# A change to a kernel

A Trainium2 kernel in Tile for eight cores. Each change is traced through the code before it is run; then its result is given, and at the end why.

## The inputs

From the reference program:

~~~python
kernel_name = 'mk_adj_preln_d1_adj_768_d8fa71'
_drawn_inputs = setup_float32
def setup_float32(seed: int = 0):
    np.random.seed(seed)
    _w = jnp.asarray
    def _rec_inputs():
        import jax
        import jax.numpy as jnp
        _gk = jax.random.key(0)
        x = -0.0004039 + 1 * jax.random.normal(jax.random.fold_in(_gk, 1), (128, 64, 768), jnp.float32)
        _w = (1.0 + jnp.arange(64, dtype=jnp.float32)) ** -0.5
        _w = _w / _w.mean()
        _pij = jnp.clip(0.125 * _w[:, None] * _w[None, :], 0.0, 1.0)
        _a = jax.random.uniform(jax.random.fold_in(_gk, 2), (128, 64, 64)) < _pij
        _af = _a.astype(jnp.float32)
        adj = _af
        return x, adj
    x, adj = _rec_inputs()
    def _L0_gnn_setup():
        import jax, jax.numpy as jnp
        import numpy as np
        B, S, H, L = (32, 512, 768, 2)
        def _layer_norm(z, a, b, eps=0.001):
            mu = jnp.mean(z, axis=-1, keepdims=True)
            sigma = jnp.std(z, axis=-1, keepdims=True, ddof=1)
            return (z - mu) / (sigma + eps) * a + b
        key = jax.random.key(0)
        ks = jax.random.split(key, 6)
        hidden_state = jax.random.normal(ks[0], (B, S, H), dtype=jnp.float32)
        adjacency_matrix = (jax.random.uniform(ks[1], (B, S, S)) < 0.2).astype(jnp.float32)
        W_left = 0.05 * jax.random.normal(ks[2], (L, H, H), dtype=jnp.float32)
        W_right = 0.05 * jax.random.normal(ks[3], (L, H, H), dtype=jnp.float32)
        W_lin = 0.05 * jax.random.normal(ks[4], (L, H, H), dtype=jnp.float32)
        b_lin = jnp.zeros((L, H), dtype=jnp.float32)
        ln_a = jnp.ones((L, H), dtype=jnp.float32)
        ln_b = jnp.zeros((L, H), dtype=jnp.float32)
        return {'hidden_state': hidden_state, 'adjacency_matrix': adjacency_matrix, 'W_left': W_left, 'W_right': W_right, 'W_lin': W_lin, 'b_lin': b_lin, 'ln_a': ln_a, 'ln_b': ln_b}
    _L0_gnn_all = _L0_gnn_setup()
    _L0_gnn_in = {k: v for k, v in _L0_gnn_all.items() if k in ('W_left', 'W_right', 'W_lin', 'b_lin', 'ln_a', 'ln_b', )}
    del _L0_gnn_all
    return {
        "x": x,
        "adj": adj,
        "L0_gnn_W_left": _L0_gnn_in["W_left"],
        "L0_gnn_W_right": _L0_gnn_in["W_right"],
        "L0_gnn_W_lin": _L0_gnn_in["W_lin"],
        "L0_gnn_b_lin": _L0_gnn_in["b_lin"],
        "L0_gnn_ln_a": _L0_gnn_in["ln_a"],
        "L0_gnn_ln_b": _L0_gnn_in["ln_b"],
    }
def setup_float32(seed=0):
    import zlib
    import numpy as np
    out = dict(_drawn_inputs(seed))
    spreads = {'L0_gnn_b_lin': (0.0, 0.1), 'L0_gnn_ln_a': (1.0, 0.2), 'L0_gnn_ln_b': (0.0, 0.1)}
    factors = {}
    for name, (base, spread) in spreads.items():
        noise = np.random.default_rng([zlib.crc32(name.encode()), seed]).standard_normal(out[name].shape)
        drawn = base * np.exp(spread * noise) if base else spread * noise
        out[name] = jnp.asarray(drawn.astype(out[name].dtype))
    for name, factor in factors.items():
        out[name] = (out[name] * factor).astype(out[name].dtype)
    return out
def setup_inputs():
    return {k: jnp.asarray(v).astype(jnp.bfloat16) for k, v in setup_float32(0).items()}
~~~

## The kernel

This version passes the check below.

~~~python
import math
from contextlib import ExitStack
import concourse.tile as tile
from concourse import bass, mybir
from concourse.libnrt import PhysicalAddress, logical_to_physical_core_id
from concourse.masks import make_identity
from concourse.kernels.custom_comms.operand import get_peer_info
FP32 = mybir.dt.float32
BF16 = mybir.dt.bfloat16
ACT = mybir.ActivationFunctionType
ALU = mybir.AluOpType
ENG = mybir.EngineType
P = 128
H = 768
HH = H // 2
C = H // P
S = 64
NT = 8
NARMS = 512
def input_shard_spec():
    return {
        "x": (("core_a", "core_b", "hbm"), None, None),
        "adj": (("core_a", "core_b", "hbm"), None, None),
    }
def _core(arm, rank):
    base = arm.logical - arm.logical % 8
    phys = logical_to_physical_core_id(base + rank, arm.node_id_4, trn_type="TRN2")
    return PhysicalAddress.from_phys(phys, node_id=arm.node_id_4)
def kernel(tc, ins, outs):
    nc = tc.nc
    W_l, W_r, W_n = ins["L0_gnn_W_left"], ins["L0_gnn_W_right"], ins["L0_gnn_W_lin"]
    b_lin, ln_a, ln_b = ins["L0_gnn_b_lin"], ins["L0_gnn_ln_a"], ins["L0_gnn_ln_b"]
    xf = ins["x"].rearrange("g s h -> (g s) h")
    adj = ins["adj"]
    outf = outs[0].rearrange("g s h -> (g s) h")
    inv_t = 1.0 / math.sqrt(H)
    with ExitStack() as es, ExitStack() as l0:
        def pool(name, bufs, stack=es, **k):
            return stack.enter_context(tc.tile_pool(name=name, bufs=bufs, **k))
        const = pool("const", 1)
        wpool = pool("w", 1)
        acts = pool("acts", 1)
        npool = pool("n", 2)
        work = pool("work", 2)
        opool = pool("o", 3)
        tailp = pool("tail", 1)
        small = pool("small", 8)
        spool = pool("sc", 2)
        ps_big = pool("psbig", 3, space=bass.MemoryType.PSUM)
        ps_sc = pool("pssc", 2, space=bass.MemoryType.PSUM)
        w0 = pool("w0", 1, l0)
        z0 = pool("z0", 3, l0)
        xt = [acts.tile([P, H], BF16, name=f"x{t}") for t in range(NT)]
        hlt_ = [acts.tile([P, H + 2], BF16, name=f"hl{i}") for i in range(4)]
        bx = [acts.tile([P, H], BF16, name=f"bx{t}") for t in range(NT)]
        h0 = [w0.tile([P, C, P], BF16, name=f"h0_{t}") for t in range(NT)]
        h1 = [acts.tile([P, C, P], BF16, name=f"h1_{t}") for t in range(NT)]
        wl = [w0.tile([P, C, H], BF16, name="wl0"), wpool.tile([P, C, H], BF16, name="wl1")]
        wr = [w0.tile([P, C, H], BF16, name="wr0"), wpool.tile([P, C, H], BF16, name="wr1")]
        wT = [w0.tile([P, C, H], BF16, name="wT0"), wpool.tile([P, C, H], BF16, name="wT1")]
        def tr_tile():
            return ps_big.tile([P, 16, P], BF16, name="big")
        def load_x(t):
            nc.sync.dma_start(out=xt[t][:], in_=xf[t * P : (t + 1) * P, :])
        def load_w(w, src, l, cs=range(C)):
            for c in cs:
                nc.sync.dma_start(out=w[:, c, :], in_=src[l, c * P : (c + 1) * P, :])
        ident = const.tile([P, P], BF16, name="ident")
        make_identity(nc, ident[:])
        ones = const.tile([1, P], BF16, name="ones")
        nc.vector.memset(ones[:], 1.0)
        wsrc = const.tile([P, 512], BF16, name="wsrc")
        nc.vector.memset(wsrc[:], 0.0)
        mhalf = const.tile([P, 1], FP32, name="mhalf")
        phalf = const.tile([P, 1], FP32, name="phalf")
        nc.vector.memset(mhalf[:], -0.5)
        nc.vector.memset(phalf[:], 0.5)
        a1 = const.tile([P, H], BF16, name="a1")
        b1 = const.tile([P, H], BF16, name="b1")
        adj_n = const.tile([P, NT, S], BF16, name="adj_n")
        adj_c = const.tile([P, NT // 2, 2, S], BF16, name="adj_c")
        blin = [const.tile([P, H], BF16, name=f"blin{l}") for l in range(2)]
        ab = [w0.tile([P, H], BF16, name=f"ab{i}") for i in range(2)]
        load_x(0)
        for k in range(2):
            nc.sync.dma_start_transpose(
                out=wT[0][:, :, k * HH : (k + 1) * HH], in_=W_n[0, k * HH : (k + 1) * HH, :]
            )
            if k == 0:
                load_x(1)
        load_w(wl[0], W_l, 0, range(4))
        nc.sync.dma_start(out=blin[0][:], in_=b_lin[0, :].partition_broadcast(P))
        load_w(wl[0], W_l, 0, range(4, C))
        load_x(2)
        load_x(3)
        load_w(wr[0], W_r, 0)
        nc.sync.dma_start(out=adj_n[:], in_=adj.rearrange("(t g) i j -> (g i) t j", g=2))
        for u in range(2):
            for g in range(2):
                nc.sync.dma_start(
                    out=adj_c[u * S : (u + 1) * S, :, g, :],
                    in_=adj.rearrange("(v u g) i j -> u g i v j", u=2, g=2)[u, g],
                )
        nc.sync.dma_start(out=ab[0][:], in_=ln_a[0, :].partition_broadcast(P))
        nc.sync.dma_start(out=ab[1][:], in_=ln_b[0, :].partition_broadcast(P))
        for t in range(4, NT):
            load_x(t)
        nc.sync.dma_start(out=a1[:], in_=ln_a[1, :].partition_broadcast(P))
        nc.sync.dma_start(out=b1[:], in_=ln_b[1, :].partition_broadcast(P))
        nc.sync.dma_start(out=blin[1][:], in_=b_lin[1, :].partition_broadcast(P))
        pT = [const.tile([P, P], BF16, name=f"pT{i}") for i in range(4)]
        for p in pT:
            nc.gpsimd.memset(p[:], 0.0)
        for q in hlt_:
            nc.gpsimd.memset(q[:, H : H + 1], 1.0)
        mLR = const.tile([P, NT, 2, S], BF16, name="mLR")
        adjT = const.tile([P, NT, S], BF16, name="adjT")
        def prep_masks():
            tp = ps_sc.tile([P, 4, P], BF16, name="sc")
            for v in range(NT // 2):
                nc.tensor.transpose(tp[:, v, :], adj_c[:, v].rearrange("p g j -> p (g j)"), ident[:])
            nc.vector.tensor_copy(adjT[:], tp[:, :4].rearrange("p v (u i) -> p (v u) i", u=2))
            for g in range(2):
                rows = slice(g * S, (g + 1) * S)
                nc.gpsimd.affine_select(
                    out=mLR[rows, :, 0, :], in_=adjT[rows], pattern=[[0, NT], [-1, S]], compare_op=ALU.is_ge,
                    fill=0.0, base=0, channel_multiplier=1,
                )
                nc.gpsimd.affine_select(
                    out=mLR[rows, :, 1, :], in_=adj_n[rows], pattern=[[0, NT], [1, S]], compare_op=ALU.is_gt,
                    fill=0.0, base=0, channel_multiplier=-1,
                )
        def stats(src):
            st = small.tile([P, 2, 6], FP32, name="st")
            mv = small.tile([P, 2], FP32, name="mv")
            for k in range(2):
                nc.vector.bn_stats(st[:, k, :], src[:, k * HH : (k + 1) * HH])
            nc.vector.bn_aggr(mv[:], st[:])
            return mv
        xs = {}
        def x_stats(t):
            mv = stats(xt[t][:])
            ve = small.tile([P, 1], FP32, name="ve")
            nc.vector.tensor_scalar(ve[:], mv[:, 1:2], 1e-5, None, op0=ALU.add)
            rs = small.tile([P, 1], FP32, name="rs")
            nc.gpsimd.tensor_tensor(rs[:], ve[:], mhalf[:], op=ALU.pow)
            xs[t] = (mv, rs)
        def x_z(t):
            mv, rs = xs[t]
            z = z0.tile([P, H], BF16, name="zx")
            nc.vector.tensor_scalar(z[:], xt[t][:], mv[:, 0:1], rs[:], op0=ALU.subtract, op1=ALU.mult)
            xs[t] = z
        def x_tr(t):
            tp = tr_tile()
            for c in range(C):
                nc.tensor.transpose(tp[:, c, :], xs[t][:, c * P : (c + 1) * P], ident[:])
            nc.scalar.activation(h0[t][:], tp[:, :C], ACT.Relu)
        def x_bias(t):
            mv, rs = xs[t]
            nm = small.tile([P, 1], FP32, name="nmx")
            nc.vector.tensor_scalar(nm[:], mv[:, 0:1], rs[:], -1.0, op0=ALU.mult, op1=ALU.mult)
            xs[t] = (nm, rs)
        def x_dma(t):
            nm, rs = xs[t]
            zr = z0.tile([P, H], BF16, name="zr")
            nc.scalar.activation(zr[:], xt[t][:], ACT.Relu, bias=nm[:], scale=rs[:])
            nc.sync.dma_start_transpose(out=h0[t][:], in_=zr[:])
        def halves(ap):
            return ap.rearrange("p (k f) -> p k f", k=2)
        def proj(w, h, dst, ks=(0, 1), ps=None):
            if ps is None:
                ps = ps_big.tile([P, 2, 512], FP32, name="big")
            for hc in range(ks[0] * 3, ks[-1] * 3 + 3):
                o = ps[:, hc // 3, (hc % 3) * P : (hc % 3 + 1) * P]
                for oc in range(C):
                    nc.tensor.matmul(
                        o, lhsT=w[:, oc, hc * P : (hc + 1) * P], rhs=h[:, oc, :],
                        start=(oc == 0), stop=(oc == C - 1),
                    )
            if 1 in ks:
                nc.scalar.copy(halves(dst.rearrange("p c n -> p (c n)")), ps[:, :, :HH])
            return ps
        lps = {}
        def LIh(l, t, k):
            last = l == 1 and t == NT - 1
            if k == 0 or last:
                lps[l, t] = ps_big.tile([P, 2, 512], FP32, name="big")
            ps = lps[l, t]
            h = hsrc[l][t]
            for kc in range(C):
                nc.tensor.matmul(
                    ps[:, k, :HH], lhsT=h[:, kc, :], rhs=wT[l][:, kc, k * HH : (k + 1) * HH],
                    start=(kc == 0), stop=(kc == C - 1 and not last),
                )
            if last:
                nc.tensor.matmul(
                    ps[:, k, :HH], lhsT=ones[:], rhs=blin[l][0:1, k * HH : (k + 1) * HH], start=False, stop=True
                )
            if last:
                q = hlt_[t % 4]
                ks = slice(k * HH, (k + 1) * HH)
                nc.scalar.copy(q[:, ks], ps[:, k, :HH])
                hls[l, t] = q
            elif k == 1:
                q = hlt_[t % 4]
                nc.vector.tensor_tensor(halves(q[:, :H]), ps[:, :, :HH], halves(blin[l][:]), op=ALU.add)
                hls[l, t] = q
        def scores(hs, nns, t0, fill=None):
            n = len(hs)
            ps = ps_sc.tile([P, 2, P], FP32, name="sc")
            for i in range(n):
                for kc in range(C):
                    for g in range(2):
                        r = slice(g * S, (g + 1) * S)
                        nc.tensor.matmul(
                            ps[r, i, :], lhsT=hs[i][:, kc, r], rhs=nns[i][:, :, kc, r],
                            start=(kc == 0), stop=(kc == C - 1),
                        )
            pv = ps[:, :n, :].rearrange("p i (d s) -> p i d s", d=2)
            tb = spool.tile([P, 2, 2, S], FP32, name="tb")
            ta = spool.tile([P, 2, S], FP32, name="ta")
            te = spool.tile([P, 2, S], FP32, name="te")
            ts = slice(t0, t0 + n)
            nc.vector.tensor_tensor(tb[:, :n], pv, mLR[:, ts], op=ALU.mult)
            nc.vector.tensor_tensor(ta[:, :n], tb[:, :n, 0, :], tb[:, :n, 1, :], op=ALU.add)
            nc.scalar.activation(te[:, :n], ta[:, :n], ACT.Exp, scale=inv_t)
            if fill is not None:
                fill()
            for i in range(n):
                for g in range(2):
                    r = slice(g * S, (g + 1) * S)
                    nc.vector.tensor_tensor(pT[(t0 + i) % 4][r, r], te[r, i, :], adjT[r, t0 + i, :], op=ALU.mult)
        def attend(t, hlt):
            ps = ps_big.tile([P, 2, 512], FP32, name="big")
            p = pT[t % 4]
            nc.tensor.matmul(ps[:, 1, : HH + 1], lhsT=p[:], rhs=hlt[:, HH : H + 1], start=True, stop=True)
            nc.tensor.matmul(ps[:, 0, :HH], lhsT=p[:], rhs=hlt[:, :HH], start=True, stop=True)
            r = small.tile([P, 1], FP32, name="r")
            nc.vector.tensor_scalar(r[:], ps[:, 1, HH : HH + 1], 1e-10, None, op0=ALU.add)
            nc.vector.reciprocal(r[:], r[:])
            c = work.tile([P, H], BF16, name="c")
            nc.scalar.activation(halves(c[:]), ps[:, :, :HH], ACT.Identity, scale=r[:])
            return c
        def c_stats(c):
            mv = stats(c[:])
            sd = small.tile([P, 1], FP32, name="sd")
            nc.gpsimd.tensor_tensor(sd[:], mv[:, 1:2], phalf[:], op=ALU.pow)
            return mv, sd
        def inv_den(sd):
            ri = small.tile([P, 1], FP32, name="ri")
            nc.vector.tensor_scalar(ri[:], sd[:], math.sqrt(H / (H - 1.0)), 1e-3, op0=ALU.mult, op1=ALU.add)
            nc.vector.reciprocal(ri[:], ri[:])
            return ri
        zq = {}
        hls = {}
        nn = {}
        hsrc = [h0, h1]
        def LI(l, t):
            LIh(l, t, 0)
            LIh(l, t, 1)
        def NL(l, t):
            nn[l, t] = npool.tile([P, 2, C, P], BF16, name=f"nn{t % 2}")
            proj(wl[l], hsrc[l][t], nn[l, t][:, 0])
        def NLa(l, t):
            nn[l, t] = npool.tile([P, 2, C, P], BF16, name=f"nn{t % 2}")
            return proj(wl[l], hsrc[l][t], nn[l, t][:, 0], (0,))
        def NLb(l, t, ps):
            proj(wl[l], hsrc[l][t], nn[l, t][:, 0], (1,), ps)
        def NR(l, t):
            proj(wr[l], hsrc[l][t], nn[l, t][:, 1])
        def NRh(l, t, k, ps=None):
            return proj(wr[l], hsrc[l][t], nn[l, t][:, 1], (k,), ps)
        def SC(l, *g, fill=None):
            scores([hsrc[l][t] for t in g], [nn[l, t] for t in g], g[0], fill)
        def CT0(*g):
            cs = [attend(t, hls[0, t]) for t in g]
            st = [c_stats(c) for c in cs]
            t1s = []
            for t, c, (mv, sd) in zip(g, cs, st):
                t1 = z0.tile([P, H], BF16, name="t0")
                nc.vector.scalar_tensor_tensor(
                    t1[:], c[:], mv[:, 0:1], ab[0][:], op0=ALU.subtract, op1=ALU.mult
                )
                t1s.append(t1)
            for t, t1, (mv, sd) in zip(g, t1s, st):
                ri = inv_den(sd)
                z = z0.tile([P, H], BF16, name="z")
                nc.vector.scalar_tensor_tensor(z[:], t1[:], ri[:], ab[1][:], op0=ALU.mult, op1=ALU.add)
                zq[t] = z
        def h_tr(t):
            zr = z0.tile([P, H], BF16, name="zr")
            nc.scalar.activation(zr[:], zq[t][:], ACT.Relu)
            nc.sync.dma_start_transpose(out=h1[t][:], in_=zr[:])
        def add_bx(t):
            nc.gpsimd.tensor_tensor(bx[t][:], xt[t][:], b1[:], op=ALU.add)
        def warm(n):
            ps = ps_sc.tile([P, 512], FP32, name="sc")
            for i in range(n):
                nc.tensor.matmul(ps[:], lhsT=ident[:], rhs=wsrc[:], start=True, stop=True)
        with tc.manual_schedule(engines={ENG.PE, ENG.DVE, ENG.Activation, ENG.Pool}):
            x_stats(0)
            x_z(0)
            warm(9)
            x_tr(0)
            warm(2)
            x_stats(1)
            LIh(0, 0, 0)
            x_z(1)
            x_tr(1)
            LIh(0, 0, 1)
            nc.sync.dma_start_transpose(out=wT[1][:], in_=W_n[1, :, :])
            load_w(wl[1], W_l, 1)
            load_w(wr[1], W_r, 1)
            x_stats(2)
            LI(0, 1)
            x_z(2)
            x_stats(3)
            NL(0, 0)
            x_z(3)
            x_tr(2)
            NL(0, 1)
            LI(0, 2)
            prep_masks()
            x_tr(3)
            NR(0, 0)
            x_stats(4)
            x_bias(4)
            x_stats(5)
            x_bias(5)
            NR(0, 1)
            x_dma(4)
            x_dma(5)
            LI(0, 3)
            SC(0, 0, 1)
            for a, b, e, f in ((0, 1, 2, 3), (2, 3, 4, 5), (4, 5, 6, 7)):
                if a == 2:
                    LIh(0, e, 1)
                elif a == 4:
                    LI(0, e)
                NL(0, e)
                CT0(a, b)
                NL(0, f)
                if a == 2:
                    x_dma(6)
                NR(0, e)
                if a == 2:
                    x_dma(7)
                NR(0, f)
                if a > 0:
                    h_tr(a - 2)
                    LI(0, f)
                else:
                    LIh(0, 4, 0)
                SC(0, e, f)
                if a == 0:
                    for t in (6, 7):
                        x_stats(t)
                        x_bias(t)
                else:
                    h_tr(b - 2)
                for t in (a, b):
                    add_bx(t)
            LI(1, 0)
            NL(1, 0)
            CT0(6, 7)
            add_bx(6)
            add_bx(7)
            NL(1, 1)
            h_tr(4)
            NR(1, 0)
            h_tr(5)
            NR(1, 1)
            h_tr(6)
            LI(1, 1)
            h_tr(7)
            l0.close()
            recv = pool("recv", 1).tile([P, NT, 7, H], BF16, name="recv")
            with tc.collective(replica_groups=[list(range(8))], shared_outs=[recv[:]], sems=NT + 4) as cc:
                def exchange(t, parts, sems, nrow):
                    rows = [slice(g * P // nrow, (g + 1) * P // nrow) for g in range(nrow)]
                    pieces = [(o, cs, rs) for o, cs in parts for rs in rows]
                    for arm in tc.SwitchCoreId([ENG.Pool, ENG.SP], n=NARMS):
                        rank = arm.logical % 8
                        if rank == 0:
                            if t == 0:
                                cc.wait_entry_barrier(synchronizes=[])
                            total = sum(
                                get_peer_info(_core(arm, r), arm.pa).peer_dma_mask.bit_count() for r in range(1, 8)
                            )
                            for o, cs in parts:
                                nc.sync.dma_start(out=outf[t * P : (t + 1) * P, cs], in_=o[:])
                            for sem, (o, cs, rs) in zip(sems, pieces):
                                cc.wait_inc(cc.sems[sem], total, acquire=[recv[rs, t, :, cs]])
                                nc.sync.dma_start(
                                    out=outf[NT * P :, cs].rearrange("(r t p) h -> t p r h", r=7, p=P)[t, rs],
                                    in_=recv[rs, t, :, cs],
                                )
                        else:
                            dst = _core(arm, 0)
                            for sem, (o, cs, rs) in zip(sems, pieces):
                                cc.remote_dma(
                                    recv[rs, t, rank - 1, cs], o[rs, :], remote_sem=cc.sems[sem],
                                    pid=dst.pnc, routing_id=dst.rid,
                                    dma_engine_mask=get_peer_info(arm.pa, dst).peer_dma_mask,
                                )
                def send(t, o):
                    if t < 6:
                        exchange(t, [(o, slice(0, H))], [t], 1)
                    else:
                        exchange(t, [(o, slice(0, H))], [6, 7], 2)
                def emit(t, o, v):
                    nc.vector.tensor_tensor(o[:], v[:], xt[t][:], op=ALU.max)
                    send(t, o)
                def CTa(*g):
                    cs = [attend(t, hls[1, t]) for t in g]
                    return [(t, c, *c_stats(c)) for t, c in zip(g, cs)]
                def scale1(t, c, mv, sd):
                    t1 = work.tile([P, H], BF16, name="t1")
                    nc.vector.scalar_tensor_tensor(
                        t1[:], c[:], mv[:, 0:1], a1[:], op0=ALU.subtract, op1=ALU.mult
                    )
                    return t1
                def finish1v(t, t1, sd, ri=None):
                    if ri is None:
                        ri = inv_den(sd)
                    v = work.tile([P, H], BF16, name="v")
                    nc.vector.scalar_tensor_tensor(v[:], t1[:], ri[:], bx[t][:], op0=ALU.mult, op1=ALU.add)
                    return v
                def finish1(t, t1, sd):
                    emit(t, opool.tile([P, H], BF16, name="o"), finish1v(t, t1, sd))
                def put(t, v):
                    emit(t, opool.tile([P, H], BF16, name="o"), v)
                def CTv(t):
                    ((_, c, mv, sd),) = CTa(t)
                    return finish1v(t, scale1(t, c, mv, sd), sd)
                def CT1(*g):
                    for t, c, mv, sd in CTa(*g):
                        finish1(t, scale1(t, c, mv, sd), sd)
                def CTlast(t, mid):
                    ps = [ps_big.tile([P, 2, 512], FP32, name="big") for k in range(2)]
                    p = pT[t % 4]
                    q = hls[1, t]
                    nc.tensor.matmul(ps[0][:, 1, 0:1], lhsT=p[:], rhs=q[:, H : H + 1], start=True, stop=True)
                    nc.tensor.matmul(ps[0][:, 0, :HH], lhsT=p[:], rhs=q[:, :HH], start=True, stop=True)
                    nc.tensor.matmul(ps[1][:, 0, :HH], lhsT=p[:], rhs=q[:, HH:H], start=True, stop=True)
                    r = small.tile([P, 1], FP32, name="r")
                    nc.vector.tensor_scalar(r[:], ps[0][:, 1, 0:1], 1e-10, None, op0=ALU.add)
                    nc.vector.reciprocal(r[:], r[:])
                    mid()
                    c = [tailp.tile([P, HH], BF16, name=f"c_{k}") for k in range(2)]
                    st = small.tile([P, 2, 6], FP32, name="st")
                    mv = small.tile([P, 2], FP32, name="mv")
                    nc.scalar.activation(c[0][:], ps[0][:, 0, :HH], ACT.Identity, scale=r[:])
                    nc.scalar.activation(c[1][:], ps[1][:, 0, :HH], ACT.Identity, scale=r[:])
                    for k in range(2):
                        nc.vector.bn_stats(st[:, k, :], c[k][:])
                    nc.vector.bn_aggr(mv[:], st[:])
                    sd = small.tile([P, 1], FP32, name="sd")
                    nc.gpsimd.tensor_tensor(sd[:], mv[:, 1:2], phalf[:], op=ALU.pow)
                    t1 = [tailp.tile([P, HH], BF16, name=f"t1_{k}") for k in range(2)]
                    cols = [slice(k * HH, (k + 1) * HH) for k in range(2)]
                    for k in range(2):
                        nc.vector.scalar_tensor_tensor(
                            t1[k][:], c[k][:], mv[:, 0:1], a1[:, cols[k]], op0=ALU.subtract, op1=ALU.mult
                        )
                    ri = inv_den(sd)
                    v = [tailp.tile([P, HH], BF16, name=f"v_{k}") for k in range(2)]
                    o = [tailp.tile([P, HH], BF16, name=f"o_{k}") for k in range(2)]
                    nc.scalar.activation(t1[1][:], t1[1][:], ACT.Identity, scale=ri[:])
                    nc.vector.scalar_tensor_tensor(
                        v[0][:], t1[0][:], ri[:], bx[t][:, cols[0]], op0=ALU.mult, op1=ALU.add
                    )
                    nc.vector.tensor_tensor(o[0][:], v[0][:], xt[t][:, cols[0]], op=ALU.max)
                    nc.vector.tensor_tensor(v[1][:], t1[1][:], bx[t][:, cols[1]], op=ALU.add)
                    nc.vector.tensor_tensor(o[1][:], v[1][:], xt[t][:, cols[1]], op=ALU.max)
                    exchange(t, list(zip(o, cols)), range(8, 12), 2)
                SC(1, 0, 1)
                LI(1, 2)
                NL(1, 2)
                CT1(0, 1)
                NL(1, 3)
                NR(1, 2)
                NR(1, 3)
                LI(1, 3)
                SC(1, 2, 3)
                LI(1, 4)
                NL(1, 4)
                p2, p3 = CTa(2, 3)
                finish1(2, scale1(*p2), p2[3])
                t3 = scale1(*p3)
                NR(1, 4)
                LIh(1, 5, 0)
                v3 = []
                SC(1, 4, fill=lambda: v3.append(finish1v(3, t3, p3[3])))
                put(3, v3[0])
                LIh(1, 5, 1)
                NL(1, 5)
                v4 = CTv(4)
                NR(1, 5)
                LIh(1, 6, 0)
                SC(1, 5, fill=lambda: put(4, v4))
                LIh(1, 6, 1)
                NL(1, 6)
                v5 = CTv(5)
                NR(1, 6)
                pl = NLa(1, 7)
                SC(1, 6, fill=lambda: put(5, v5))
                NLb(1, 7, pl)
                pr = NRh(1, 7, 0)
                (p6,) = CTa(6)
                t6 = scale1(*p6)
                NRh(1, 7, 1, pr)
                LIh(1, 7, 0)
                r6 = []
                SC(1, 7, fill=lambda: r6.append(inv_den(p6[3])))
                LIh(1, 7, 1)
                v6 = finish1v(6, t6, None, r6[0])
                CTlast(7, lambda: put(6, v6))
~~~

## The check

Each version is built for the chip and then run in the instruction-level simulator with its race detector on. The run must end, and the outputs must be finite and agree with the reference within bounds. A version can fail by a data race, a semaphore race, a deadlock, NaN or inf, wrong values, a read of memory that it has not written, or a refusal by the build. The simulator fills memory that was never written with NaN and refuses most reads of bytes that still belong to an earlier tile. Tile gives a tile its slot at its first write; tiles of one tag take their slots in the order in which the code first writes them, while other ready work may be reordered; a deadlock over slots is found when the kernel is built.

## Change 1, to the kernel above

~~~diff
--- before.py
+++ after.py
@@ -90,8 +90,8 @@
                 load_x(1)
         load_w(wl[0], W_l, 0, range(4))
         nc.sync.dma_start(out=blin[0][:], in_=b_lin[0, :].partition_broadcast(P))
+        load_x(2)
         load_w(wl[0], W_l, 0, range(4, C))
-        load_x(2)
         load_x(3)
         load_w(wr[0], W_r, 0)
         nc.sync.dma_start(out=adj_n[:], in_=adj.rearrange("(t g) i j -> (g i) t j", g=2))
@@ -339,13 +339,16 @@
                     LI(0, e)
                 NL(0, e)
                 CT0(a, b)
+                if a == 2:
+                    x_stats(7)
+                    x_bias(7)
                 NL(0, f)
                 if a == 2:
                     x_dma(6)
                 NR(0, e)
+                NR(0, f)
                 if a == 2:
                     x_dma(7)
-                NR(0, f)
                 if a > 0:
                     h_tr(a - 2)
                     LI(0, f)
@@ -353,9 +356,8 @@
                     LIh(0, 4, 0)
                 SC(0, e, f)
                 if a == 0:
-                    for t in (6, 7):
-                        x_stats(t)
-                        x_bias(t)
+                    x_stats(6)
+                    x_bias(6)
                 else:
                     h_tr(b - 2)
                 for t in (a, b):
@@ -486,14 +488,13 @@
                 LI(1, 4)
                 NL(1, 4)
                 p2, p3 = CTa(2, 3)
-                finish1(2, scale1(*p2), p2[3])
-                t3 = scale1(*p3)
+                v2 = finish1v(2, scale1(*p2), p2[3])
                 NR(1, 4)
                 LIh(1, 5, 0)
-                v3 = []
-                SC(1, 4, fill=lambda: v3.append(finish1v(3, t3, p3[3])))
-                put(3, v3[0])
+                SC(1, 4, fill=lambda: put(2, v2))
                 LIh(1, 5, 1)
+                v3 = finish1v(3, scale1(*p3), p3[3])
+                put(3, v3)
                 NL(1, 5)
                 v4 = CTv(4)
                 NR(1, 5)
@@ -501,18 +502,35 @@
                 SC(1, 5, fill=lambda: put(4, v4))
                 LIh(1, 6, 1)
                 NL(1, 6)
-                v5 = CTv(5)
+                (p5,) = CTa(5)
+                t5 = scale1(*p5)
                 NR(1, 6)
                 pl = NLa(1, 7)
-                SC(1, 6, fill=lambda: put(5, v5))
+                r5 = []
+                SC(1, 6, fill=lambda: r5.append(inv_den(p5[3])))
                 NLb(1, 7, pl)
-                pr = NRh(1, 7, 0)
-                (p6,) = CTa(6)
-                t6 = scale1(*p6)
-                NRh(1, 7, 1, pr)
+                v5 = finish1v(5, t5, None, r5[0])
+                c6 = attend(6, hls[1, 6])
+                put(5, v5)
+                mv6, sd6 = c_stats(c6)
+                t6 = scale1(6, c6, mv6, sd6)
+                NR(1, 7)
                 LIh(1, 7, 0)
+                v6 = [tailp.tile([P, HH], BF16, name=f"w{k}") for k in range(2)]
+                o6 = [tailp.tile([P, HH], BF16, name=f"q{k}") for k in range(2)]
+                cols6 = [slice(k * HH, (k + 1) * HH) for k in range(2)]
                 r6 = []
-                SC(1, 7, fill=lambda: r6.append(inv_den(p6[3])))
+                def half6(k):
+                    if k == 0:
+                        r6.append(inv_den(sd6))
+                    nc.vector.scalar_tensor_tensor(
+                        v6[k][:], t6[:, cols6[k]], r6[0][:], bx[6][:, cols6[k]], op0=ALU.mult, op1=ALU.add
+                    )
+                    if k == 1:
+                        nc.vector.tensor_tensor(o6[1][:], v6[1][:], xt[6][:, cols6[1]], op=ALU.max)
+                SC(1, 7, fill=lambda: half6(0))
+                nc.vector.tensor_tensor(o6[0][:], v6[0][:], xt[6][:, cols6[0]], op=ALU.max)
                 LIh(1, 7, 1)
-                v6 = finish1v(6, t6, None, r6[0])
-                CTlast(7, lambda: put(6, v6))
+                half6(1)
+                exchange(6, list(zip(o6, cols6)), [6, 7], 1)
+                CTlast(7, lambda: None)
~~~

### Trace

1. The diff, hunk by hunk.
 - `load_x(2)` moves ahead of `load_w(wl[0], W_l, 0, range(4, C))`: buffer `xt[2]`, DMA order only.
 - `x_stats(7)`/`x_bias(7)` move from trip a=0 to trip a=2, after `CT0(2,3)`: `small` tags `st, mv, ve, rs, nmx`. `NR(0, f)` moves ahead of `x_dma(7)`: tag `big`, `nn1`.
 - Trip a=0 keeps `x_stats(6)`, `x_bias(6)` only.
 - Layer 1, t=2,3: `put(2, v2)` becomes the fill of `SC(1, 4)`; t=3 is finished after `LIh(1, 5, 1)`: `work` tags `t1, v, c`.
 - t=5: `inv_den` is the fill of `SC(1, 6)`, `put(5, v5)` follows `attend(6)`. `NRh` halves become `NR(1, 7)`.
 - t=6: four new `tailp` tiles `w0, w1, q0, q1` of [128, 384] BF16, column halves, and `exchange(6, list(zip(o6, cols6)), [6, 7], 1)`. `CTlast` gets an empty `mid`.

2. The load move. Does any reader of `xt[2]` or `wl[0]` depend on queue order? `x_stats(2)` reads `xt[2]` and `NL(0,0)` reads `wl[0]`; both are Tile tiles, so their readers get completion waits. The bytes and destinations are unchanged. Closed.

3. `xs[7]`. On trip a=2 (e=4, f=5), `x_stats(7)` sets `(mv, rs)`, `x_bias(7)` replaces it by `(nm, rs)`, and `x_dma(7)` unpacks `nm, rs = xs[t]` later in the same trip. For t=6 the pair is written on trip 0 and read on trip 1. The `rs` and `nmx` tags have 8 slots and no other users, so at most 8 first writes in all: no slot is reused. `mv` of 7 is read only by `x_bias(7)`, right behind it. Trip a=4 reads `h0[6]` and `h0[7]`, written by the transposes issued on trip a=2. Closed.

4. Can moving `NR(0, 5)` ahead of `x_dma(7)` close a cycle? ACT now runs the copy of `NR(0,5)`, then the Relu of 7. The copy needs PE matmuls on `h0[5]`, filled by `x_dma(5)` before the loop, and `wr[0]`. Neither needs `x_dma(7)`. The `zr` tag order stays 6, 7, then `h_tr(0)`; with 3 slots, each reuse waits for a transpose DMA already issued. No cycle.

5. The DVE chain of `x_bias(7)`: it waits for the Pool `pow`. Pool has in front the `pow`s of `CT0(2,3)` and `add_bx(0..1)`. Those `pow`s need statistics earlier in DVE order, and the adds need `xt` and `b1`. Nothing in front waits on a later DVE instruction.

6. t=2 and 3. `v2 = finish1v(2, scale1(*p2), p2[3])`; `p2` is `(t, c, mv, sd)`, so index 3 is `sd`. `v` slots: v2, v3, v4 rotate over two; v4's first write needs the slot of v2, whose last reader is `put(2, v2)` inside `SC(1, 4)`, earlier on DVE. `c` slots: c2, c3, then c4 takes c2's slot after `scale1(*p2)`. c3 is read by `scale1(*p3)` before `CTv(4)`. `t1`: t2, t3, t4, each read at once. Exchanges still appear in the order 2, 3, 4, so the three `o` slots rotate as before. Closed.

7. t=5. `t5` stays live while `SC(1,6)` runs; its next same-tag neighbour is `t6`, which takes the other slot. `r5[0]` is appended inside `fill()`, which `scores` calls at trace time, so the list is filled before `finish1v(5, t5, None, r5[0])`. With `ri` given, `sd=None` is unused.

8. `attend(6, hls[1, 6])` stands after `SC(1, 6)`, which writes `pT[2]`, and after `LIh(1, 6, 1)`, which sets `hls[1, 6]`. DVE order is v5, reciprocal for 6, `o5`, `bn_stats` of c6. ACT produces c6 from that reciprocal, which precedes the statistics on DVE. Pool does `exchange(5)` before the `pow` of 6; `o5` precedes that on DVE. Closed.

9. PSUM tag `big`, three slots: NR(1,6)=a, pl=b, attend6=c, NR(1,7)=a, LIh(1,7,0)=b, LIh(1,7,1)=c, CTlast=a,b. Each reuse needs an ACT read that stands earlier in ACT order: the NR(1,6) copy, `NLb` copy, c6, NR(1,7) copy, first half of q7. DVE's read of attend6's row sum also comes earlier. Could `pl` held across `SC(1, 6)` block? No `big` tile is requested in `scores`, which uses `ps_sc`. No cycle. Full-tile slot sharing also keeps new accumulation groups out of a live bank.

10. The half-width t=6. Writers: `t6` whole by `scale1(6, c6, mv6, sd6)`; `bx[6]` by `add_bx(6)`; `r6[0]` at k=0 in the fill. `half6(0)` writes `v6[0]`, the following line `o6[0]`; `half6(1)` writes `v6[1]` and `o6[1]`. All four tiles are complete before `exchange`. Operands are BF16 SBUF halves at byte 0 or 768, with partition-0 starts and one [P,1] scalar: legal on VectorE, and the equal start quadrants avoid the hazard in the Trainium skill's VectorE page. `t6`'s tag has no later user, because `CTlast` takes its `t1_k` from `tailp`.

11. The exchange: `nrow=1` gives `rows=[0:128]`; two parts give two pieces, zipped with semaphores 6 and 7. Each of ranks 1 to 7 sends one remote DMA per piece, [128,384] into `recv[0:128, 6, rank-1, cs]`. Rank 0 waits per semaphore for `total`, the summed mask bit counts, one DMA per sender. Is that count shape-dependent? The formula has no shape in it: t<6 uses [128,768] and t=7 [64,384] with the same `total`. Semaphores 0–5 and 8–11 belong to other tiles, so no shared semaphore. Acquire regions cover columns 0–383 and 384–767, all of tile 6. The local output also covers both column slices.

12. Does a peer ever wait on rank 0 here? The printed waits are only in the `rank == 0` arm, so SP or Pool waits there end once peers send. `exchange(6)` precedes the `CTlast` `pow` on Pool, and its inputs precede `CTlast` on DVE. No deadlock.

13. Space, near the limit. Bytes per partition, padded to 32: const 13,888; w 27,648; acts 12,288+6,272+12,288+12,288=43,136; n 12,288; work 9,216; o 4,608; tail 6,144; small 288·8=2,304; sc 4,096. Sum 123,328. `recv` is 8·7·768·2=86,016, giving 209,344 before. The four new tiles add 4·768=3,072: 212,416. The Trainium skill's SBUF page gives about 208 KiB usable, about 212,800, leaving about 400. The l0 phase is 123,328+3,072+61,440=187,840, lower. It fits by this sum; small builder constants are not printed, and about 400 bytes leaves some risk.

14. `mid()` as `lambda: None` removes only the DVE work already done in `half6`. `v_k`, `o_k` and the new tags are distinct, so `CTlast` overwrites nothing pending. The last exchange uses 4 pieces with semaphores 8–11, unchanged.

15. Weighing: no ordering, naming or value fault was found. The riskiest new access is tile 6's two-piece exchange, closed by `zip(sems, pieces)` with disjoint `cols6` and one semaphore each. The remaining doubt is the space margin of about 400 bytes. The forecast is a pass.

Verdict before the run: it passes the check (chance of passing: 80 in 100).

### Result

The version deadlocked.

~~~text
concourse.bass_interp.DeadlockException: Deadlock detected!
Tile z_971 (needed by I-972, InstTensorScalarPtr from kernel.py::288) is waiting for a slot of tag 'z' (without tag= or offset=, a tile's tag is its name) of pool 'z0' (bufs=3); all of that tag's slots are held by z_706, z_711, z_966.
If the tiles on a line above must be live at the same time, raise bufs= for their tag or give some of them another tag.
Core 0, ins I-975, InstBNStats from kernel.py::137 deadlocked waiting for instruction I-972, InstTensorScalarPtr from kernel.py::288 to start in instruction I-975
Core 0, ins I-976, InstBNStats from kernel.py::137 deadlocked waiting for instruction I-975, InstBNStats from kernel.py::137 to start in instruction I-976
Core 0, ins I-977, InstBNStatsAggregate from kernel.py::138 deadlocked waiting for instruction I-976, InstBNStats from kernel.py::137 to complete in instruction I-977
Core 0, ins I-977, InstBNStatsAggregate from kernel.py::138 deadlocked waiting for instruction I-975, InstBNStats from kernel.py::137 to complete in instruction I-977
Core 0, ins I-979, InstTensorScalarPtr from kernel.py::144 deadlocked waiting for instruction I-977, InstBNStatsAggregate from kernel.py::138 to complete in instruction I-979
Core 0, ins I-981, InstTensorTensor from kernel.py::146 deadlocked waiting for instruction I-979, InstTensorScalarPtr from kernel.py::144 to complete in instruction I-981
Core 0, ins I-983, InstTensorScalarPtr from kernel.py::161 deadlocked waiting for instruction I-977, InstBNStatsAggregate from kernel.py::138 to complete in instruction I-983
Core 0, ins I-983, InstTensorScalarPtr from kernel.py::161 deadlocked waiting for instruction I-981, InstTensorTensor from kernel.py::146 to complete in instruction I-983
Core 0, ins I-983, InstTensorScalarPtr from kernel.py::161 deadlocked waiting for instruction I-979, InstTensorScalarPtr from kernel.py::144 to start in instruction I-983
Core 0, ins I-1103, InstActivation from kernels/tile_own_8
~~~

## Trying a fix

Tag `z` has three slots: `z_706`, `z_711` are `zq[0]`, `zq[1]`; `z_966`, `z_971` are `zq[2]`, `zq[3]`. I-972 on line 288 writes `zq[3]` and needs the slot freed by the Relu of `h_tr(0)`. On ACT that Relu follows `x_dma(7)`, whose Relu reads `rs` and `nmx`. The change writes those behind `CT0(2, 3)`: `bn_stats` I-975, then aggregate I-977, `ve` I-979, `pow` I-981 and `nmx` I-983, all held behind I-972. I-1103, where the message is cut, is likely the Relu of `x_dma(7)`. The cycle came with `x_stats(7)` and `x_bias(7)` placed after `CT0(a, b)`. They must precede the blocked write. Putting them before `CT0` keeps their move to trip a=2; a fourth `z` slot would cost space.

~~~diff
--- before.py
+++ after.py
@@ -339,8 +339,8 @@
                     LI(0, e)
                 NL(0, e)
-                CT0(a, b)
                 if a == 2:
                     x_stats(7)
                     x_bias(7)
+                CT0(a, b)
                 NL(0, f)
                 if a == 2:
~~~

The statistics of tile 7 then need only `xt[7]` and a Pool `pow` behind `add_bx(0)` and `add_bx(1)`, so `x_dma(7)` and `h_tr(0)` can run and free the slot. `NR(0, 5)` ahead of them needs slots freed before `zq[3]`. No tile is added. The remaining risks are the space margin of about 400 bytes and a fault in layer 1 that the deadlock hid; its slot orders show none. Chance of passing: 86 in 100.

The patched version passed the check.

The run confirms that the cycle is gone and that no hidden fault stops the check; the patched version was not run on a chip. The patch cures the fault. The statistics of tile 7 stay on trip a=2 but give up their place after `CT0(2, 3)`. "They must precede the blocked write" is too strong: by the code, a fourth `z` slot would also break the cycle, and step 13's sum for the l0 phase leaves room for one.

## Why change 1 failed

`tc.manual_schedule` lists DVE and Activation, so each engine keeps the written order, and a first write that waits for a slot holds everything behind it on its engine. Before the change the statistics of tile 7 stood on trip a=0, ahead of the fourth `z` write, so `x_dma(7)` could not make `h_tr(0)` wait for that write, and three slots sufficed. With the patch they stand ahead of that write again.

On a chip. The build stops while the instructions are being ordered, so no program exists and nothing reaches a chip.

The trace in hindsight. Step 5 went wrong: "Nothing in front waits on a later DVE instruction." It looked only at Pool's queue and never counted slots for the `z` writes in `CT0(2, 3)`, which stand directly in front on DVE. Step 4's "No cycle" holds for the move of `NR(0, 5)` that it asks about, and "Neither needs `x_dma(7)`" is true of that copy's inputs, but the step checks only the copy of `NR(0, f)` and tag `zr`, not that `h_tr(0)`, the reader that frees a `z` slot, queues behind `x_dma(7)`.

Counting would have shown it: `z0 = pool("z0", 3, l0)`, two `z` tiles from trip 0 and two from trip 2, no `h_tr` in between. The fourth write has to wait for a later ACT instruction, so nothing ahead of that on ACT may depend on later DVE work. The patched version meets this rule.

Step 3's "`mv` of 7 is read only by `x_bias(7)`" is not exact: `x_stats(7)` itself reads `mv[:, 1:2]` for `ve`; this changes nothing. Step 14's "only the DVE work already done in `half6`" is not exact either: `put(6, v6)` also sent tile 6, which the explicit `exchange(6, ...)` now does, and `o6[0]` is written outside `half6`; this changes nothing for the cause. The byte sum in step 13 recounts correctly.

To carry over. When a producer moves later on an engine with a fixed written order, count slots for every tile write now ahead of it. If one waits for a release on another engine, check that neither that release nor anything ahead of it needs the moved producer.
